# A change to a kernel

A Trainium2 kernel in Tile. Each change is traced through the code before it is run; then its result is given, and at the end why.

## The inputs

From the reference program:

~~~python
kernel_name = 'mk_adj_resnorm_d4_adj_256_8a2271'
~~~

The reference program's inputs, by name, type and shape:

~~~text
x: float32 [128, 64, 256]
adj: float32 [128, 64, 64]
nodemask: float32 [128, 64]
L0_gnn_W1: float32 [5, 256, 512]
L0_gnn_b1: float32 [5, 512]
L0_gnn_W2: float32 [5, 512, 256]
L0_gnn_b2: float32 [5, 256]
L0_gnn_fusion_w: float32 [5]
L1_gnn_W: float32 [256, 256]
L1_gnn_b: float32 [256]
L2_gnn_W: float32 [256, 256]
L2_gnn_conv_w: float32 [4]
L2_gnn_conv_b: float32 [1]
L3_gnn_weight: float32 [5, 256, 256]
L3_gnn_w_ih: float32 [768, 256]
L3_gnn_w_hh: float32 [768, 256]
L3_gnn_b_ih: float32 [768]
L3_gnn_b_hh: float32 [768]
~~~

## The kernel

This version passes the check below. Lines that stand in the diff are not repeated here, as marked.

~~~python
from contextlib import ExitStack
import numpy as np
import concourse.bass as bass
import concourse.tile as tile
from concourse import mybir
from concourse._compat import with_exitstack
F32 = mybir.dt.float32
AF = mybir.ActivationFunctionType
ALU = mybir.AluOpType
AX = mybir.AxisListType
PSUM = bass.MemoryType.PSUM
B, N, D, HID, L = 128, 64, 256, 512, 5
NG, NJ = 5, 25
GROUPS = [
    list(range(25)),
    [0, 1, 2, 3, 4, 5, 6, 7, 8],
    [0, 9, 10, 11, 12, 13, 14],
    [6, 7, 8, 12, 13, 14],
    [3, 4, 5, 9, 10, 11],
]
CB = 8
NCH = B // CB
NP = CB // 2
SB = 16
NS = B // SB
RUNS = [[(0, 25)], [(0, 9)], [(0, 1), (9, 6)], [(6, 3), (12, 3)], [(3, 3), (9, 3)]]
TILES = [(0, 4 * i, 4) for i in range(4)] + [(1, 8 * i, 8) for i in range(2)] + [(g, 0, SB) for g in (2, 3, 4)]
NT = len(TILES)
TROWS = [n * len(GROUPS[g]) for g, _, n in TILES]
TR = max(TROWS)
TOFF = [sum(TROWS[:t]) for t in range(NT)]
NC0 = sum(TROWS)
EPS_LN = 1e-5
@with_exitstack
def gnn_stack(
    ctx: ExitStack,
    tc: tile.TileContext,
    x: bass.AP,
    adj: bass.AP,
    maskT: bass.AP,
    w1: bass.AP,
    b1T: bass.AP,
    w2: bass.AP,
    b2: bass.AP,
    fusion_w: bass.AP,
    l1w: bass.AP,
    l1b: bass.AP,
    l2wT: bass.AP,
    conv_w: bass.AP,
    conv_b: bass.AP,
    wlT: bass.AP,
    wihT: bass.AP,
    whhT: bass.AP,
    bihT: bass.AP,
    bhhT: bass.AP,
    c_ident: bass.AP,
    c_pair: bass.AP,
    c_block0: bass.AP,
    c_eye0: bass.AP,
    out: bass.AP,
# ... lines 61 to 172 stand in the diff
        s = small.tile([p, n], F32, name=name + "s")
        nc.vector.tensor_add(s, v, z)
        r = small.tile([p, n], F32, name=name + "r")
        nc.gpsimd.tensor_tensor(r, s, mhalf[:p, :n], ALU.pow)
        o = small.tile([p, n], F32, name=name + "o")
        nc.vector.scalar_tensor_tensor(o, v, 0.0, r, op0=ALU.not_equal, op1=ALU.mult)
        return o
    def layernorm(y):
        st = small.tile([128, NP, 6], F32, name="st")
        mv = small.tile([128, NP, 2], F32, name="mv")
        for p in range(NP):
            nc.vector.bn_stats(st[:, p, :], y[:, p, :])
            nc.vector.bn_aggr(mv[:, p, :], st[:, p, :])
        ve = small.tile([128, NP], F32, name="ve")
        nc.vector.tensor_scalar(ve, mv[:, :, 1], EPS_LN, None, op0=ALU.add)
        rs = small.tile([128, NP], F32, name="rs")
        nc.gpsimd.tensor_tensor(rs, ve, mhalf[:, :NP], ALU.pow)
        for p in range(NP):
# ... lines 191 to 198 stand in the diff
                nc.tensor.matmul(
                    p[:, q * 128 : (q + 1) * 128], src[:, q, k * 128 : (k + 1) * 128], m[:, q, :], start=True, stop=True
                )
# ... lines 202 to 328 stand in the diff
        rdeg = small.tile([128, NP], F32, name="rdeg")
        nc.vector.tensor_scalar(rdeg, rsum, 1.0, None, op0=ALU.add)
        rinv = small.tile([128, NP], F32, name="rinv")
# ... lines 332 to 348 stand in the diff
        nc.vector.scalar_tensor_tensor(
            poly, p, cw[:, 3:4], cI[:, 2, None, :].to_broadcast([128, NP, 128]), op0=ALU.mult, op1=ALU.add
        )
        yield
        ag = gather(xt, AT1, "ag1")
        for k in (1, 0):
# ... lines 355 to 361 stand in the diff
            p = psum("pd").rearrange("p (q d) -> p q d", q=2)
            for h in range(2):
                q = 2 * u + h
                for k in range(2):
                    nc.tensor.matmul(
                        p[:, h, :], ag[:, k, q * 128 : (q + 1) * 128], L1W[:, k, :], start=k == 0, stop=k == 1
                    )
            nc.vector.tensor_add(xt[:, 2 * u : 2 * u + 2, :], p, xt[:, 2 * u : 2 * u + 2, :])
        nc.vector.tensor_add(xt, xt, l1bs[:, None, :].to_broadcast([128, NP, D]))
        layernorm(xt)
        yield
        ag = gather(xt, poly, "ag2")
        yield
        for u in range(NP // 2):
            p = psum("pd").rearrange("p (q d) -> p q d", q=2)
            for h in range(2):
                q = 2 * u + h
                for k in range(2):
# ... lines 380 to 386 stand in the diff
        layernorm(xt)
        state[c] = (xt, A01)
# ... lines 389 to 405 stand in the diff
                )
                for p, q, last in ((pn, 4 + j, True), (pr, j, False), (pz, 2 + j, False)):
                    for k in range(2):
# ... lines 409 to 444 stand in the diff
                    nc.tensor.transpose(p[:, q * 128 : (q + 1) * 128], hT[:, k, q * 128 : (q + 1) * 128], ident)
                pv = p.rearrange("p (q f) -> p q f", q=NP)
                f = slice(k * 128, (k + 1) * 128)
                if l < L - 1:
                    nc.scalar.copy(h[:, :, f], pv)
                else:
                    for q in range(NP):
                        nc.vector.scalar_tensor_tensor(
# ... lines 453 to 491 stand in the diff
    pair = np.repeat((b128[:, None] == np.arange(2)[None]).astype(np.float32), N, axis=1).reshape(128, 2, N)
    block = np.zeros((TR, 4, TR), np.float32)
    eye = np.zeros((TR, NT, NJ), np.float32)
    for t, (g, _, nb) in enumerate(TILES):
        graph = np.concatenate([np.repeat(np.arange(nb), n) for _, n in RUNS[g]])
        local = np.concatenate(
            [sum(m for _, m in RUNS[g][:i]) + np.tile(np.arange(n), nb) for i, (_, n) in enumerate(RUNS[g])]
        )
        r = TROWS[t]
        block[:r, min(g, 3), :r] = graph[:, None] == graph[None]
        eye[np.arange(r), t, local] = 1.0
    return {"ident": ident, "pair": pair, "block0": block, "eye0": eye}
def kernel(**inputs):
    import concourse.bacc as _bacc
    from concourse.bass_utils import run_bass_kernel_spmd as _run
    def columns(v, n):
        return np.asarray(v).reshape(n, 128).T
    given = {
        "x": inputs["x"],
        "adj": inputs["adj"],
        "maskT": columns(inputs["nodemask"], B // 2),
        "w1": inputs["L0_gnn_W1"],
        "b1T": columns(inputs["L0_gnn_b1"], NG * 4),
        "w2": inputs["L0_gnn_W2"],
        "b2": inputs["L0_gnn_b2"],
        "fusion_w": inputs["L0_gnn_fusion_w"],
        "l1w": inputs["L1_gnn_W"],
        "l1b": inputs["L1_gnn_b"],
        "l2wT": np.asarray(inputs["L2_gnn_W"]).T,
        "conv_w": inputs["L2_gnn_conv_w"],
        "conv_b": inputs["L2_gnn_conv_b"],
        "wlT": np.asarray(inputs["L3_gnn_weight"]).transpose(0, 2, 1),
        "wihT": np.asarray(inputs["L3_gnn_w_ih"]).T,
        "whhT": np.asarray(inputs["L3_gnn_w_hh"]).T,
        "bihT": columns(inputs["L3_gnn_b_ih"], 6),
        "bhhT": columns(inputs["L3_gnn_b_hh"], 6),
    }
    given.update({f"c_{k}": v for k, v in _constants().items()})
    nc = _bacc.Bacc("TRN2", target_bir_lowering=False, num_devices=1)
    arrays, args = {}, {}
    for name, v in given.items():
        a = np.ascontiguousarray(v)
        arrays[f"in_{name}_dram"] = a
        args[name] = nc.dram_tensor(f"in_{name}_dram", a.shape, mybir.dt.from_np(a.dtype), kind="ExternalInput").ap()
    args["out"] = nc.dram_tensor("out_0_dram", (B, N, D), F32, kind="ExternalOutput").ap()
    with tile.TileContext(nc) as tc:
        gnn_stack(tc, **args)
    r = _run(nc, [arrays], core_ids=[0])
    return r.results[0]["out_0_dram"]
~~~

## The check

Each version is built for the chip and then run in the instruction-level simulator with its race detector on. The run must end, and the outputs must be finite and agree with the reference within bounds. A version can fail by a data race, a semaphore race, a deadlock, NaN or inf, wrong values, a read of memory that it has not written, or a refusal by the build. The simulator fills memory that was never written with NaN and refuses most reads of bytes that still belong to an earlier tile. Tile gives a tile its slot at its first write; tiles of one tag take their slots in the order in which the code first writes them, while other ready work may be reordered; a deadlock over slots is found when the kernel is built.

## Change 1, to the kernel above

~~~diff
--- before.py
+++ after.py
@@ -61,112 +61,14 @@
 ):
     nc = tc.nc
     wp = ctx.enter_context(tc.tile_pool(name="wp", bufs=1))
-    work = ctx.enter_context(tc.tile_pool(name="work", bufs=1))
-    small = ctx.enter_context(tc.tile_pool(name="small", bufs=2))
-    pg = ctx.enter_context(tc.tile_pool(name="pg", bufs=4, space=PSUM))
-    pt = ctx.enter_context(tc.tile_pool(name="pt", bufs=4, space=PSUM))
-    def const(src, shape, name, eng=None):
-        t = wp.tile(shape, F32, name=name)
+    small = ctx.enter_context(tc.tile_pool(name="small", bufs=4))
+    dram = ctx.enter_context(tc.tile_pool(name="dram", bufs=1, space=bass.MemoryType.DRAM))
+    def const(src, shape, name, eng=None, pool=wp):
+        t = pool.tile(shape, F32, name=name)
         (eng or nc.sync).dma_start(t, src)
         return t
-    def spread(src, n, name, p=128):
-        return const(bass.AP(tensor=src.tensor, offset=src.offset, ap=[[0, p], [1, n]]), [p, n], name)
-    def psum(name):
-        return pt.tile([128, 512], F32, tag="pt", name=name)
-    xv = x.rearrange("(c p two) n d -> c (two n) p d", p=NP, two=2)
-    av = adj.rearrange("(c p two) n m -> c (two n) p m", p=NP, two=2)
-    ov = out.rearrange("(c p two) n d -> c (two n) p d", p=NP, two=2)
-    def load(c):
-        a64 = work.tile([128, NP, N], F32, name="a64", bufs=2)
-        nc.sync.dma_start(a64, av[c])
-        xt = work.tile([128, NP, D], F32, name="xt", bufs=3)
-        nc.sync.dma_start(xt, xv[c])
-        return a64, xt
-    a0 = [wp.tile([TR, NT, NJ], F32, name=f"a0_{i}") for i in range(2)]
-    for t in a0:
-        nc.vector.memset(t, 0.0)
-    A0 = wp.tile([TR, NT, TR], F32, name="A0")
-    nc.gpsimd.memset(A0, 0.0)
-    def load0(s):
-        xg = work.tile([TR, NT, D], F32, name="xg", bufs=1)
-        for t, (g, b0, nb) in enumerate(TILES):
-            b = slice(s * SB + b0, s * SB + b0 + nb)
-            row = 0
-            for f, n in RUNS[g]:
-                rows = slice(row, row + nb * n)
-                row += nb * n
-                col = 0
-                for fc, m in RUNS[g]:
-                    nc.sync.dma_start(a0[s % 2][rows, t, col : col + m], adj[b, f : f + n, fc : fc + m])
-                    col += m
-                nc.sync.dma_start(xg[rows, t, :], x[b, f : f + n, :])
-        return a0[s % 2], xg
-    loaded0 = {0: load0(0)}
-    loaded = {0: load(0), 1: load(1)}
-    ident = const(c_ident, [128, 128], "ident", nc.scalar)
-    pair = const(c_pair, [128, 2, N], "pair", nc.scalar)
-    eye0 = const(c_eye0, [TR, NT, NJ], "eye0", nc.scalar)
-    block0 = const(c_block0, [TR, 4, TR], "block0", nc.scalar)
-    b1 = const(b1T, [128, NG * 4], "b1", nc.scalar)
-    W1 = wp.tile([128, NG, 2, HID], F32, name="W1")
-    W2 = wp.tile([128, NG, 4, D], F32, name="W2")
-    for g in range(NG):
-        nc.scalar.dma_start(W1[:, g], w1[g].rearrange("(k p) e -> p k e", p=128))
-        nc.gpsimd.dma_start(W2[:, g], w2[g].rearrange("(k p) e -> p k e", p=128))
-    b2 = const(b2.rearrange("g (k p) -> p (g k)", p=128), [128, NG * 2], "b2")
-    fw = spread(fusion_w, NG, "fw")
-    cw = spread(conv_w, 4, "cw")
-    cb = spread(conv_b, 1, "cb")
-    l1bs = spread(l1b, D, "l1bs")
-    L1W = const(l1w.rearrange("(k p) e -> p k e", p=128), [128, 2, D], "L1W")
-    L2W = const(l2wT.rearrange("(k p) e -> p k e", p=128), [128, 2, D], "L2W")
-    WHH = const(whhT.rearrange("(k p) e -> p k e", p=128), [128, 2, 3 * D], "WHH", nc.gpsimd)
-    bih = const(bihT, [128, 6], "bih")
-    bhh = const(bhhT, [128, 6], "bhh")
-    mask = const(maskT, [128, B // 2], "mask")
-    mhalf = wp.tile([128, NT], F32, name="mhalf")
-    nc.vector.memset(mhalf, -0.5)
-    brz = wp.tile([128, 4], F32, name="brz")
-    nc.vector.tensor_add(brz, bih[:, 0:4], bhh[:, 0:4])
-    fm = small.tile([128, 1], F32, name="fm")
-    nc.vector.tensor_reduce(fm, fw, AX.X, ALU.max, negate=True)
-    fe = small.tile([128, NG], F32, name="fe")
-    nc.scalar.activation(fe, fw, AF.Exp, bias=fm)
-    fs = small.tile([128, 1], F32, name="fs")
-    nc.vector.reduce_sum(fs, fe, axis=AX.X)
-    fr = small.tile([128, 1], F32, name="fr")
-    nc.vector.reciprocal(fr, fs)
-    gw = wp.tile([128, NG], F32, name="gw")
-    nc.vector.tensor_scalar(gw, fe, fr, None, op0=ALU.mult)
-    gb2 = wp.tile([128, NG, 2], F32, name="gb2")
-    nc.vector.tensor_mul(gb2, b2.rearrange("p (g k) -> p g k", k=2), gw[:, :, None].to_broadcast([128, NG, 2]))
-    fusedT = wp.tile([128, 2, SB, N], F32, name="fusedT")
-    nc.gpsimd.memset(fusedT, 0.0)
-    cI = wp.tile([128, 3, 128], F32, name="cI")
-    for k in range(3):
-        nc.vector.tensor_scalar(cI[:, k, :], ident, cw[:, k : k + 1], None, op0=ALU.mult)
-    V = wp.tile([128, L, 2, 3 * D], F32, name="V")
-    def fold():
-        ih, wl = [], []
-        for q in range(3):
-            t = work.tile([128, 2, D], F32, tag="ew", name=f"ih{q}", bufs=7)
-            nc.gpsimd.dma_start(t, wihT[:, q * D : (q + 1) * D].rearrange("(k p) e -> p k e", p=128))
-            ih.append(t)
-        for l in range(L):
-            t = work.tile([128, 2, D], F32, tag="ew", name=f"wl{l}", bufs=7)
-            nc.gpsimd.dma_start(t, wlT[l].rearrange("(k p) e -> p k e", p=128))
-            wl.append(t)
-        yield
-        for l in range(L):
-            for j in range(2):
-                for q in range(3):
-                    p = psum("pf")
-                    for k in range(2):
-                        nc.tensor.matmul(
-                            p[:, :D], wl[l][:, k, j * 128 : (j + 1) * 128], ih[q][:, k, :], start=k == 0, stop=k == 1
-                        )
-                    nc.vector.tensor_copy(V[:, l, j, q * D : (q + 1) * D], p[:, :D])
-            yield
+    def spread(src, n, name, pool=wp):
+        return const(bass.AP(tensor=src.tensor, offset=src.offset, ap=[[0, 128], [1, n]]), [128, n], name, pool=pool)
     def inv_sqrt(v, n, p, name):
         z = small.tile([p, n], F32, name=name + "z")
         nc.vector.tensor_scalar(z, v, 0.0, None, op0=ALU.is_equal)
@@ -191,8 +93,268 @@
             nc.vector.tensor_scalar(
                 y[:, p, :], y[:, p, :], mv[:, p, 0:1], rs[:, p : p + 1], op0=ALU.subtract, op1=ALU.mult
             )
-    def gather(src, m, name):
-        a = work.tile([128, 2, NP * 128], F32, tag="ag", name=name, bufs=1)
+    def interleave(*gens):
+        gens = list(gens)
+        while gens:
+            for g in list(gens):
+                try:
+                    next(g)
+                except StopIteration:
+                    gens.remove(g)
+    xv = x.rearrange("(c p two) n d -> c (two n) p d", p=NP, two=2)
+    av = adj.rearrange("(c p two) n m -> c (two n) p m", p=NP, two=2)
+    ov = out.rearrange("(c p two) n d -> c (two n) p d", p=NP, two=2)
+    mhalf = wp.tile([128, NT], F32, name="mhalf")
+    nc.vector.memset(mhalf, -0.5)
+    x1 = [dram.tile([128, NP, D], F32, name=f"x1_{c}") for c in range(NCH)]
+    with ExitStack() as c0:
+        w0 = c0.enter_context(tc.tile_pool(name="w0", bufs=1))
+        work = c0.enter_context(tc.tile_pool(name="work0", bufs=1))
+        pt = c0.enter_context(tc.tile_pool(name="pt0", bufs=8, space=PSUM))
+        def psum(name):
+            return pt.tile([128, 512], F32, tag="pt", name=name)
+        a0 = [w0.tile([TR, NT, NJ], F32, name=f"a0_{i}") for i in range(2)]
+        for t in a0:
+            nc.vector.memset(t, 0.0)
+        A0 = w0.tile([TR, NT, TR], F32, name="A0")
+        nc.gpsimd.memset(A0, 0.0)
+        def load0(s):
+            xg = work.tile([TR, NT, D], F32, name="xg", bufs=2)
+            for t, (g, b0, nb) in enumerate(TILES):
+                b = slice(s * SB + b0, s * SB + b0 + nb)
+                row = 0
+                for f, n in RUNS[g]:
+                    rows = slice(row, row + nb * n)
+                    row += nb * n
+                    col = 0
+                    for fc, m in RUNS[g]:
+                        nc.sync.dma_start(a0[s % 2][rows, t, col : col + m], adj[b, f : f + n, fc : fc + m])
+                        col += m
+                    nc.sync.dma_start(xg[rows, t, :], x[b, f : f + n, :])
+            xt = []
+            for c in (2 * s, 2 * s + 1):
+                t = work.tile([128, NP, D], F32, name="xt0", bufs=4)
+                nc.sync.dma_start(t, xv[c])
+                xt.append(t)
+            return a0[s % 2], xg, xt
+        loaded = {0: load0(0)}
+        ident = const(c_ident, [128, 128], "ident", nc.scalar)
+        eye0 = const(c_eye0, [TR, NT, NJ], "eye0", nc.scalar, w0)
+        block0 = const(c_block0, [TR, 4, TR], "block0", nc.scalar, w0)
+        b1 = const(b1T, [128, NG * 4], "b1", nc.scalar, w0)
+        W1 = w0.tile([128, NG, 2, HID], F32, name="W1")
+        W2 = w0.tile([128, NG, 4, D], F32, name="W2")
+        for g in range(NG):
+            nc.scalar.dma_start(W1[:, g], w1[g].rearrange("(k p) e -> p k e", p=128))
+            nc.gpsimd.dma_start(W2[:, g], w2[g].rearrange("(k p) e -> p k e", p=128))
+        b2c = const(b2.rearrange("g (k p) -> p (g k)", p=128), [128, NG * 2], "b2", pool=w0)
+        fw = spread(fusion_w, NG, "fw", w0)
+        fm = small.tile([128, 1], F32, name="fm")
+        nc.vector.tensor_reduce(fm, fw, AX.X, ALU.max, negate=True)
+        fe = small.tile([128, NG], F32, name="fe")
+        nc.scalar.activation(fe, fw, AF.Exp, bias=fm)
+        fs = small.tile([128, 1], F32, name="fs")
+        nc.vector.reduce_sum(fs, fe, axis=AX.X)
+        fr = small.tile([128, 1], F32, name="fr")
+        nc.vector.reciprocal(fr, fs)
+        gw = w0.tile([128, NG], F32, name="gw")
+        nc.vector.tensor_scalar(gw, fe, fr, None, op0=ALU.mult)
+        gb2 = w0.tile([128, NG, 2], F32, name="gb2")
+        nc.vector.tensor_mul(gb2, b2c.rearrange("p (g k) -> p g k", k=2), gw[:, :, None].to_broadcast([128, NG, 2]))
+        F = w0.tile([128, 2, SB, N], F32, name="fusedT")
+        nc.gpsimd.memset(F, 0.0)
+        ready = {}
+        def prep(s):
+            a, xg, xt = loaded.pop(s)
+            ae = work.tile([TR, NT, NJ], F32, name="ae", bufs=1)
+            nc.vector.tensor_add(ae, a, eye0)
+            deg = small.tile([TR, NT], F32, name="deg")
+            nc.vector.tensor_reduce(deg, ae, AX.X, ALU.add)
+            dinv = inv_sqrt(deg, NT, TR, "d0")
+            nc.vector.tensor_mul(ae, ae, dinv[:, :, None].to_broadcast([TR, NT, NJ]))
+            yield
+            for ts, r, nb, n, m in ((slice(0, 4), 100, 4, 25, 0), (slice(4, 6), 72, 8, 9, 1)):
+                w = ts.stop - ts.start
+                nc.vector.tensor_mul(
+                    A0[:r, ts, :r].rearrange("p t (b n) -> p t b n", n=n),
+                    ae[:r, ts, None, :n].to_broadcast([r, w, nb, n]),
+                    block0[:r, None, m, :r].rearrange("p t (b n) -> p t b n", n=n).to_broadcast([r, w, nb, n]),
+                )
+            for t in range(6, NT):
+                r, m, o, c = TROWS[t], 2 if t == 6 else 3, 0, 0
+                for _, n in RUNS[TILES[t][0]]:
+                    nc.vector.tensor_mul(
+                        A0[:r, t, o : o + SB * n].rearrange("p (b n) -> p b n", n=n),
+                        ae[:r, t, None, c : c + n].to_broadcast([r, SB, n]),
+                        block0[:r, m, o : o + SB * n].rearrange("p (b n) -> p b n", n=n),
+                    )
+                    o, c = o + SB * n, c + n
+            yield
+            AT = work.tile([TR, NT, TR], F32, name="AT0", bufs=2)
+            for t0 in range(0, NT, 4):
+                n = min(4, NT - t0)
+                p = psum("pT")[:TR, : n * TR].rearrange("p (t n) -> p t n", t=n)
+                for t in range(n):
+                    nc.tensor.transpose(p[:, t, :], A0[:, t0 + t, :], ident[:TR, :TR])
+                nc.vector.tensor_mul(
+                    AT[:, t0 : t0 + n, :], p, dinv[:, t0 : t0 + n, None].to_broadcast([TR, n, TR])
+                )
+            yield
+            ag0 = work.tile([128, 2, NC0], F32, name="ag0", bufs=2)
+            half = TOFF[4]
+            for ts, o, w in ((range(4), 0, half), (range(4, NT), half, NC0 - half)):
+                for k in range(2):
+                    p = psum("pa0")
+                    for t in ts:
+                        r = TROWS[t]
+                        nc.tensor.matmul(
+                            p[:, TOFF[t] - o : TOFF[t] - o + r], xg[:r, t, k * 128 : (k + 1) * 128], AT[:r, t, :r],
+                            start=True, stop=True,
+                        )
+                    nc.scalar.copy(ag0[:, k, o : o + w], p[:, :w])
+                yield
+            ready[s] = AT, ag0, xt
+        def groups(s):
+            AT, ag0, xt = ready.pop(s)
+            hgs, s2s = {}, {}
+            def at(g):
+                ts = [t for t in range(NT) if TILES[t][0] == g]
+                return ts, TOFF[ts[0]], sum(TROWS[t] for t in ts)
+            def hidden(g):
+                _, o, w = at(g)
+                hg = work.tile([128, 4, w], F32, name="hg0" if g == 0 else "hg", bufs=1 if g == 0 else 2)
+                for e in range(4):
+                    p = psum("ph")[:, :w]
+                    for k in range(2):
+                        nc.tensor.matmul(
+                            p, W1[:, g, k, e * 128 : (e + 1) * 128], ag0[:, k, o : o + w], start=k == 0, stop=k == 1
+                        )
+                    nc.scalar.activation(hg[:, e, :], p, AF.Relu, bias=b1[:, g * 4 + e : g * 4 + e + 1])
+                hgs[g] = hg
+            def support(g):
+                ts, o, w = at(g)
+                hg, s2 = hgs.pop(g), []
+                for u in range(0, len(ts), 2):
+                    tu = ts[u : u + 2]
+                    p = psum("ps").rearrange("p (t d) -> p t d", t=2)
+                    r = TROWS[tu[0]]
+                    for h, t in enumerate(tu):
+                        for e in range(4):
+                            nc.tensor.matmul(
+                                p[:r, h, :], hg[:, e, TOFF[t] - o : TOFF[t] - o + r], W2[:, g, e, :],
+                                start=e == 0, stop=e == 3,
+                            )
+                    sv = work.tile([TR, 2, D], F32, name="s2", bufs=3)
+                    nc.scalar.copy(sv[:r, : len(tu), :], p[:r, : len(tu), :])
+                    s2 += [sv[:r, h, :] for h in range(len(tu))]
+                s2s[g] = s2
+            def add(g):
+                ts, o, w = at(g)
+                s2 = s2s.pop(g)
+                z = None if g == 0 else work.tile([128, 2, 144], F32, name="z0", bufs=2)
+                for k in range(2):
+                    p = psum("po")[:, :w]
+                    for u, t in enumerate(ts):
+                        r = TROWS[t]
+                        nc.tensor.matmul(
+                            p[:, TOFF[t] - o : TOFF[t] - o + r], s2[u][:, k * 128 : (k + 1) * 128], AT[:r, t, :r],
+                            start=True, stop=True,
+                        )
+                    nc.scalar.activation(
+                        F[:, k, :, 0:NJ] if g == 0 else z[:, k, :w],
+                        p.rearrange("p (b n) -> p b n", n=NJ) if g == 0 else p,
+                        AF.Relu, bias=gb2[:, g, k : k + 1], scale=gw[:, g : g + 1],
+                    )
+                if g:
+                    o = 0
+                    for f, n in RUNS[g]:
+                        v = F[:, :, :, f : f + n]
+                        nc.vector.tensor_add(v, v, z[:, :, o : o + SB * n].rearrange("p k (b n) -> p k b n", n=n))
+                        o += SB * n
+            for i in range(NG + 2):
+                for f, g in ((hidden, i), (support, i - 1), (add, i - 2)):
+                    if 0 <= g < NG:
+                        f(g)
+                        yield
+            ready[s, "x"] = xt
+        def residual(s):
+            for c, xt in zip((2 * s, 2 * s + 1), ready.pop((s, "x"))):
+                for t in range(NP // 2):
+                    p = psum("pse").rearrange("p (q d) -> p q d", q=2)
+                    for h in range(2):
+                        b = (c % 2) * CB + 4 * t + 2 * h
+                        for k in range(2):
+                            nc.tensor.transpose(
+                                p[:, h, k * 128 : (k + 1) * 128], F[:, k, b : b + 2, :].rearrange("p b n -> p (b n)"),
+                                ident,
+                            )
+                    nc.vector.tensor_add(xt[:, 2 * t : 2 * t + 2, :], p, xt[:, 2 * t : 2 * t + 2, :])
+                yield
+                layernorm(xt)
+                nc.sync.dma_start(x1[c], xt)
+                yield
+        for _ in prep(0):
+            pass
+        for s in range(NS):
+            beside = []
+            if s:
+                beside.append(residual(s - 1))
+            if s + 1 < NS:
+                loaded[s + 1] = load0(s + 1)
+                beside.append(prep(s + 1))
+            interleave(*beside, groups(s))
+        interleave(residual(NS - 1))
+    work = ctx.enter_context(tc.tile_pool(name="work", bufs=1))
+    pg = ctx.enter_context(tc.tile_pool(name="pg", bufs=4, space=PSUM))
+    pt = ctx.enter_context(tc.tile_pool(name="pt", bufs=4, space=PSUM))
+    def psum(name):
+        return pt.tile([128, 512], F32, tag="pt", name=name)
+    def load(c):
+        a64 = work.tile([128, NP, N], F32, name="a64", bufs=4)
+        nc.sync.dma_start(a64, av[c])
+        xt = work.tile([128, NP, D], F32, name="xt", bufs=6)
+        nc.sync.dma_start(xt, x1[c])
+        return a64, xt
+    loaded = {0: load(0), 1: load(1)}
+    pair = const(c_pair, [128, 2, N], "pair", nc.scalar)
+    cw = spread(conv_w, 4, "cw")
+    cb = spread(conv_b, 1, "cb")
+    l1bs = spread(l1b, D, "l1bs")
+    L1W = const(l1w.rearrange("(k p) e -> p k e", p=128), [128, 2, D], "L1W")
+    L2W = const(l2wT.rearrange("(k p) e -> p k e", p=128), [128, 2, D], "L2W")
+    WHH = const(whhT.rearrange("(k p) e -> p k e", p=128), [128, 2, 3 * D], "WHH", nc.gpsimd)
+    bih = const(bihT, [128, 6], "bih")
+    bhh = const(bhhT, [128, 6], "bhh")
+    mask = const(maskT, [128, B // 2], "mask")
+    brz = wp.tile([128, 4], F32, name="brz")
+    nc.vector.tensor_add(brz, bih[:, 0:4], bhh[:, 0:4])
+    cI = wp.tile([128, 3, 128], F32, name="cI")
+    for k in range(3):
+        nc.vector.tensor_scalar(cI[:, k, :], ident, cw[:, k : k + 1], None, op0=ALU.mult)
+    V = wp.tile([128, L, 2, 3 * D], F32, name="V")
+    def fold():
+        ih, wl = [], []
+        for q in range(3):
+            t = work.tile([128, 2, D], F32, tag="ew", name=f"ih{q}", bufs=12)
+            nc.gpsimd.dma_start(t, wihT[:, q * D : (q + 1) * D].rearrange("(k p) e -> p k e", p=128))
+            ih.append(t)
+        for l in range(L):
+            t = work.tile([128, 2, D], F32, tag="ew", name=f"wl{l}", bufs=12)
+            nc.gpsimd.dma_start(t, wlT[l].rearrange("(k p) e -> p k e", p=128))
+            wl.append(t)
+        yield
+        for l in range(L):
+            for j in range(2):
+                for q in range(3):
+                    p = psum("pf")
+                    for k in range(2):
+                        nc.tensor.matmul(
+                            p[:, :D], wl[l][:, k, j * 128 : (j + 1) * 128], ih[q][:, k, :], start=k == 0, stop=k == 1
+                        )
+                    nc.vector.tensor_copy(V[:, l, j, q * D : (q + 1) * D], p[:, :D])
+                yield
+    def gather(src, m, name, tag="ag"):
+        a = work.tile([128, 2, NP * 128], F32, tag=tag, name=name, bufs=3 if tag == "agg" else 2)
         for k in range(2):
             p = psum("pa")
             for q in range(NP):
@@ -202,127 +364,15 @@
             nc.scalar.copy(a[:, k, :], p)
         return a
     state = {}
-    def front0(s):
-        a, xg = loaded0.pop(s)
-        F = fusedT
-        ae = work.tile([TR, NT, NJ], F32, name="ae", bufs=1)
-        nc.vector.tensor_add(ae, a, eye0)
-        deg = small.tile([TR, NT], F32, name="deg")
-        nc.vector.tensor_reduce(deg, ae, AX.X, ALU.add)
-        dinv = inv_sqrt(deg, NT, TR, "d0")
-        nc.vector.tensor_mul(ae, ae, dinv[:, :, None].to_broadcast([TR, NT, NJ]))
-        A = A0
-        for ts, r, nb, n, m in ((slice(0, 4), 100, 4, 25, 0), (slice(4, 6), 72, 8, 9, 1)):
-            w = ts.stop - ts.start
-            nc.vector.tensor_mul(
-                A[:r, ts, :r].rearrange("p t (b n) -> p t b n", n=n),
-                ae[:r, ts, None, :n].to_broadcast([r, w, nb, n]),
-                block0[:r, None, m, :r].rearrange("p t (b n) -> p t b n", n=n).to_broadcast([r, w, nb, n]),
-            )
-        for t in range(6, NT):
-            r, m, o, c = TROWS[t], 2 if t == 6 else 3, 0, 0
-            for _, n in RUNS[TILES[t][0]]:
-                nc.vector.tensor_mul(
-                    A[:r, t, o : o + SB * n].rearrange("p (b n) -> p b n", n=n),
-                    ae[:r, t, None, c : c + n].to_broadcast([r, SB, n]),
-                    block0[:r, m, o : o + SB * n].rearrange("p (b n) -> p b n", n=n),
-                )
-                o, c = o + SB * n, c + n
-        yield
-        AT = work.tile([TR, NT, TR], F32, name="AT0", bufs=1)
-        for t0 in range(0, NT, 4):
-            n = min(4, NT - t0)
-            p = psum("pT")[:TR, : n * TR].rearrange("p (t n) -> p t n", t=n)
-            for t in range(n):
-                nc.tensor.transpose(p[:, t, :], A[:, t0 + t, :], ident[:TR, :TR])
-            nc.vector.tensor_mul(
-                AT[:, t0 : t0 + n, :], p, dinv[:, t0 : t0 + n, None].to_broadcast([TR, n, TR])
-            )
-        yield
-        ag0 = work.tile([128, 2, NC0], F32, name="ag0", bufs=1)
-        half = TOFF[4]
-        for k in range(2):
-            for ts, o, w in ((range(4), 0, half), (range(4, NT), half, NC0 - half)):
-                p = psum("pa0")
-                for t in ts:
-                    r = TROWS[t]
-                    nc.tensor.matmul(
-                        p[:, TOFF[t] - o : TOFF[t] - o + r], xg[:r, t, k * 128 : (k + 1) * 128], AT[:r, t, :r],
-                        start=True, stop=True,
-                    )
-                nc.scalar.copy(ag0[:, k, o : o + w], p[:, :w])
-            yield
-        for g in range(NG):
-            ts = [t for t in range(NT) if TILES[t][0] == g]
-            o, w = TOFF[ts[0]], sum(TROWS[t] for t in ts)
-            hg = work.tile([128, 4, w], F32, name="hg0" if g == 0 else "hg", bufs=1 if g == 0 else 2)
-            for e in range(4):
-                p = psum("ph")[:, :w]
-                for k in range(2):
-                    nc.tensor.matmul(
-                        p, W1[:, g, k, e * 128 : (e + 1) * 128], ag0[:, k, o : o + w], start=k == 0, stop=k == 1
-                    )
-                nc.scalar.activation(hg[:, e, :w], p, AF.Relu, bias=b1[:, g * 4 + e : g * 4 + e + 1])
-                if g == 0 and e == 1:
-                    yield
-            yield
-            s2 = []
-            for u in range(0, len(ts), 2):
-                tu = ts[u : u + 2]
-                p = psum("ps").rearrange("p (t d) -> p t d", t=2)
-                r = TROWS[tu[0]]
-                for h, t in enumerate(tu):
-                    for e in range(4):
-                        nc.tensor.matmul(
-                            p[:r, h, :], hg[:, e, TOFF[t] - o : TOFF[t] - o + r], W2[:, g, e, :],
-                            start=e == 0, stop=e == 3,
-                        )
-                sv = work.tile([TR, 2, D], F32, name="s2", bufs=2)
-                nc.scalar.copy(sv[:r, : len(tu), :], p[:r, : len(tu), :])
-                s2 += [sv[:r, h, :] for h in range(len(tu))]
-            yield
-            z = None if g == 0 else work.tile([128, 2, 144], F32, name="z0", bufs=1)
-            for k in range(2):
-                p = psum("po")[:, :w]
-                for u, t in enumerate(ts):
-                    r = TROWS[t]
-                    nc.tensor.matmul(
-                        p[:, TOFF[t] - o : TOFF[t] - o + r], s2[u][:, k * 128 : (k + 1) * 128], AT[:r, t, :r],
-                        start=True, stop=True,
-                    )
-                nc.scalar.activation(
-                    F[:, k, :, 0:NJ] if g == 0 else z[:, k, :w],
-                    p.rearrange("p (b n) -> p b n", n=NJ) if g == 0 else p,
-                    AF.Relu, bias=gb2[:, g, k : k + 1], scale=gw[:, g : g + 1],
-                )
-            if g:
-                o = 0
-                for f, n in RUNS[g]:
-                    v = F[:, :, :, f : f + n]
-                    nc.vector.tensor_add(v, v, z[:, :, o : o + SB * n].rearrange("p k (b n) -> p k b n", n=n))
-                    o += SB * n
-            yield
-    def front(c):
+    def mid(c):
         a64, xt = loaded.pop(c)
-        F = fusedT
-        for t in range(NP // 2):
-            p = psum("pse").rearrange("p (q d) -> p q d", q=2)
-            for h in range(2):
-                b = (c % 2) * CB + 4 * t + 2 * h
-                for k in range(2):
-                    nc.tensor.transpose(
-                        p[:, h, k * 128 : (k + 1) * 128], F[:, k, b : b + 2, :].rearrange("p b n -> p (b n)"), ident
-                    )
-            nc.vector.tensor_add(xt[:, 2 * t : 2 * t + 2, :], p, xt[:, 2 * t : 2 * t + 2, :])
-        layernorm(xt)
-        yield
-        Ab = work.tile([128, NP, 128], F32, name="Ab", bufs=1)
+        Ab = work.tile([128, NP, 128], F32, name="Ab", bufs=2)
         nc.vector.tensor_mul(
             Ab.rearrange("p q (b m) -> p q b m", b=2),
             a64[:, :, None, :].to_broadcast([128, NP, 2, N]),
             pair[:, None, :, :].to_broadcast([128, NP, 2, N]),
         )
-        A01 = work.tile([128, NP, 128], F32, name="A01", bufs=2)
+        A01 = work.tile([128, NP, 128], F32, name="A01", bufs=4)
         nc.vector.tensor_scalar(A01, Ab, 0.0, None, op0=ALU.not_equal)
         rsum = small.tile([128, NP], F32, name="rsum")
         nc.vector.tensor_reduce(rsum, a64, AX.X, ALU.add)
@@ -332,17 +382,17 @@
         nc.vector.tensor_scalar(rinv, rsum, 1e-9, None, op0=ALU.add)
         nc.vector.reciprocal(rinv, rinv)
         dinv1 = inv_sqrt(rdeg, NP, 128, "d1")
-        A1 = work.tile([128, NP, 128], F32, name="A1", bufs=1)
+        A1 = work.tile([128, NP, 128], F32, name="A1", bufs=2)
         nc.vector.tensor_add(A1, Ab, ident[:, None, :].to_broadcast([128, NP, 128]))
         nc.vector.tensor_mul(A1, A1, dinv1[:, :, None].to_broadcast([128, NP, 128]))
         nc.vector.tensor_mul(Ab, Ab, rinv[:, :, None].to_broadcast([128, NP, 128]))
         yield
-        AT1 = work.tile([128, NP, 128], F32, name="AT1", bufs=1)
+        AT1 = work.tile([128, NP, 128], F32, name="AT1", bufs=2)
         p = psum("pT1").rearrange("p (q n) -> p q n", q=NP)
         for q in range(NP):
             nc.tensor.transpose(p[:, q, :], A1[:, q, :], ident)
         nc.vector.tensor_mul(AT1, p, dinv1[:, :, None].to_broadcast([128, NP, 128]))
-        poly = work.tile([128, NP, 128], F32, tag="poly", name="poly3", bufs=2)
+        poly = work.tile([128, NP, 128], F32, tag="poly", name="poly3", bufs=4)
         p = psum("pT2").rearrange("p (q n) -> p q n", q=NP)
         for q in range(NP):
             nc.tensor.transpose(p[:, q, :], Ab[:, q, :], ident)
@@ -355,7 +405,7 @@
             p = psum("pp").rearrange("p (q n) -> p q n", q=NP)
             for q in range(NP):
                 nc.tensor.matmul(p[:, q, :], Ab[:, q, :], poly[:, q, :], start=True, stop=True)
-            poly = work.tile([128, NP, 128], F32, tag="poly", name=f"poly{k}", bufs=2)
+            poly = work.tile([128, NP, 128], F32, tag="poly", name=f"poly{k}", bufs=4)
             nc.vector.tensor_add(poly, p, cI[:, k, None, :].to_broadcast([128, NP, 128]))
         yield
         for u in range(NP // 2):
@@ -380,7 +430,7 @@
                     nc.tensor.matmul(
                         p[:, h, :], ag[:, k, q * 128 : (q + 1) * 128], L2W[:, k, :], start=k == 0, stop=k == 1
                     )
-            v = work.tile([128, 2, D], F32, name="v", bufs=1)
+            v = work.tile([128, 2, D], F32, name="v", bufs=2)
             nc.scalar.activation(v, p, AF.Identity, bias=cb)
             nc.vector.scalar_tensor_tensor(v, v, 0.2, v, op0=ALU.mult, op1=ALU.max)
             nc.vector.tensor_add(xt[:, 2 * u : 2 * u + 2, :], v, xt[:, 2 * u : 2 * u + 2, :])
@@ -389,17 +439,16 @@
         yield
     def back(c):
         xt, A01 = state.pop(c)
-        hT = work.tile([128, 2, NP * 128], F32, tag="hT", name="hT", bufs=2)
+        hT = work.tile([128, 2, NP * 128], F32, tag="hT", name="hT", bufs=4)
         for k in range(2):
             p = psum("pT3")
             for q in range(NP):
                 nc.tensor.transpose(p[:, q * 128 : (q + 1) * 128], xt[:, q, k * 128 : (k + 1) * 128], ident)
             nc.scalar.copy(hT[:, k, :], p)
-        h = xt
+        agg = gather(xt, A01, "agg", "agg")
         yield
         for l in range(L):
-            agg = work.tile([128, 2, NP * 128], F32, tag="agg", name="agg", bufs=2)
-            hn = work.tile([128, 2, NP * 128], F32, tag="hT", name="hn", bufs=2)
+            hn = work.tile([128, 2, NP * 128], F32, tag="hT", name="hn", bufs=4)
             for j in range(2):
                 pr, pz, pn, pi = (
                     pg.tile([128, NP * 128], F32, tag="pg", name=f"p{s}") for s in ("r", "z", "n", "i")
@@ -409,36 +458,28 @@
                         nc.tensor.matmul(
                             p, WHH[:, k, q * 128 : (q + 1) * 128], hT[:, k, :], start=k == 0, stop=last and k == 1
                         )
-                if j == 0:
-                    for k in range(2):
-                        p = psum("pm")
-                        for q in range(NP):
-                            nc.tensor.matmul(
-                                p[:, q * 128 : (q + 1) * 128], h[:, q, k * 128 : (k + 1) * 128], A01[:, q, :],
-                                start=True, stop=True,
-                            )
-                        nc.scalar.copy(agg[:, k, :], p)
                 for p, q, first in ((pr, j, False), (pi, 4 + j, True), (pz, 2 + j, False)):
                     for k in range(2):
                         nc.tensor.matmul(
                             p, V[:, l, k, q * 128 : (q + 1) * 128], agg[:, k, :], start=first and k == 0, stop=k == 1
                         )
-                r = work.tile([128, NP * 128], F32, tag="ew", name="r", bufs=7)
+                r = work.tile([128, NP * 128], F32, tag="ew", name="r", bufs=12)
                 nc.scalar.activation(r, pr, AF.Sigmoid, bias=brz[:, j : j + 1])
                 nc.vector.scalar_tensor_tensor(r, pn, bhh[:, 4 + j : 5 + j], r, op0=ALU.add, op1=ALU.mult)
                 nc.vector.tensor_add(r, pi, r)
-                n = work.tile([128, NP * 128], F32, tag="ew", name="n", bufs=7)
+                n = work.tile([128, NP * 128], F32, tag="ew", name="n", bufs=12)
                 nc.scalar.activation(n, r, AF.Tanh, bias=bih[:, 4 + j : 5 + j])
-                z = work.tile([128, NP * 128], F32, tag="ew", name="zg", bufs=7)
+                z = work.tile([128, NP * 128], F32, tag="ew", name="zg", bufs=12)
                 nc.scalar.activation(z, pz, AF.Sigmoid, bias=brz[:, 2 + j : 3 + j])
-                d = work.tile([128, NP * 128], F32, tag="ew", name="d", bufs=7)
+                d = work.tile([128, NP * 128], F32, tag="ew", name="d", bufs=12)
                 nc.vector.tensor_sub(d, hT[:, j, :], n)
                 nc.vector.tensor_mul(d, d, z)
                 nc.vector.tensor_add(hn[:, j, :], d, n)
-                yield
+                if j == 0:
+                    yield
             hT = hn
             if l < L - 1:
-                h = work.tile([128, NP, D], F32, name="h", bufs=1)
+                h = work.tile([128, NP, D], F32, name="h", bufs=2)
             for k in range(2):
                 p = psum("pT4")
                 for q in range(NP):
@@ -453,39 +494,22 @@
                             xt[:, q, f], pv[:, q, :], mask[:, c * NP + q : c * NP + q + 1], xt[:, q, f],
                             op0=ALU.mult, op1=ALU.add,
                         )
+            if l < L - 1:
+                agg = gather(h, A01, "agg", "agg")
             yield
         layernorm(xt)
         nc.sync.dma_start(ov[c], xt)
-        yield
-    def interleave(*gens):
-        gens = list(gens)
-        while gens:
-            for g in list(gens):
-                try:
-                    next(g)
-                except StopIteration:
-                    gens.remove(g)
-    def take(gen, n):
-        for _ in range(n):
-            yield next(gen, None)
-    def both(*gens):
-        for g in gens:
-            yield from g
-    interleave(front0(0), fold())
-    interleave(front(0))
-    half = None
-    for c in range(NCH):
-        s = c // 2 + 1
-        if c + 2 < NCH:
-            loaded[c + 2] = load(c + 2)
-        if c % 2 == 0:
-            if s < NS:
-                loaded0[s] = load0(s)
-                half = front0(s)
-            beside = both(front(c + 1), take(half, 10) if s < NS else ())
-        else:
-            beside = both(half, front(c + 1)) if s < NS else ()
-        interleave(back(c), iter(beside))
+    interleave(mid(0), mid(1), fold())
+    for u in range(0, NCH, 2):
+        nxt = []
+        for c in (u + 2, u + 3):
+            if c < NCH:
+                loaded[c] = load(c)
+                nxt.append(mid(c))
+        a, b = back(u), back(u + 1)
+        next(a)
+        next(a)
+        interleave(b, a, *nxt)
 def _constants():
     ident = np.eye(128, dtype=np.float32)
     b128 = np.arange(128) // N
~~~

### Trace

1. The diff, in order.
- Header: `small` goes to bufs=4. A DRAM pool `dram` is new, and `const`/`spread` gain `pool`.
- `interleave` and `mhalf` move up. `x1` is 16 DRAM tiles.
- New first phase under `c0`: pools `w0`, `work0`, `pt0` (8 PSUM slots), with `load0`, `prep`, `groups`, `residual`. Tags are xg 2, xt0 4, ae 1, AT0 2, ag0 2, hg0 1, hg 2, s2 3, z0 2.
- After `c0` closes: `work`, `pg` (4), `pt` (4), with `load` reading `x1`, the remaining constants and `fold`. `ew` goes to 12.
- `gather` takes a tag (ag 2, agg 3). `front0` goes and `front` becomes `mid`.
- `back`: the `pm` block is replaced by `gather` ahead of each layer. hT 4, h 2, with yields moved.
- The driver runs two chunks at a time.

2. Space. Does phase one fit in about 212,992 bytes per partition?
- NT=9, TR=112, NC0=848.
- `wp` over the whole kernel: V 30,720, WHH 6,144, L1W and L2W 4,096, cI 1,536, l1bs 1,024, ident and pair 1,024, small items about 480. That is about 45,000.
- `small` is about 3,500.
- `w0`: W1 and W2 40,960, fusedT 8,192, A0 4,032, the rest about 4,900. That is about 58,000.
- `work0`: 18,432+16,384+928+8,064+13,568+6,400+4,608+6,144+2,304 = 76,832.
- Phase one totals about 183,400.
- Phase two `work` is 4,096+24,576+24,576+8,192+12,288+4,096+8,192+4,096+4,096+8,192+4,096+16,384+8,192 = 131,072, about 180,000 in all.
- PSUM is 8 banks, then 4+4. Both phases fit.

3. Names. Does any closure see the wrong pool?
- `work`, `pt`, `psum` and `loaded` are rebound after the `with` block. Every phase-one generator is exhausted by then: `interleave(residual(NS - 1))` is the last call.
- `ident` and `mhalf` sit in `wp`, so they outlive `c0`. `eye0`, `block0`, `b1`, `fw` and `gw` sit in `w0` and are read only there.
- The x1 tiles have distinct names, as `a0_{i}` has in a bufs=1 pool where both tiles stay live.

4. Order in phase one. `groups(s)` writes the single `F` while `residual(s-1)` reads it in the same `interleave`. Can new data be traced ahead of old reads?
- `residual` reads F in its steps 1 (batches 0–7) and 3 (batches 8–15).
- `groups` runs hidden0; hidden1, support0; hidden2, support1, add0. The first F write is step 6.
- Each round runs the residual first, so both reads are traced before the write, and Tile orders the write after them. For s=7 the same rounds hold without `prep`; the final residual runs alone.
- Columns 25–63 come from the memset and are never written otherwise. Columns 0–24 are overwritten by g=0 before the adds.

5. `prep` and its hand-over.
- `prep(s+1)` ends inside iteration s and sets `ready[s+1]`; `groups` pops it next iteration. `ready[s, "x"]` is set at the end of `groups`, and `residual` pops it lazily one iteration later.
- AT0 and ag0 with two slots: the tile of s+2 is written in iteration s+1, after `groups(s)` ended.
- a0 alternates. `load0(2)` writes `a0[0]`, which `prep(0)` read earlier.
- A0 is rebuilt after the earlier transposes, into the same cells, with the rest zeroed by memset. Rows past r have degree 0; `inv_sqrt` gives 0 there by the `not_equal` factor, without NaN.
- ag0 halves are 400 and 448 columns, each below 512.

6. s2 with 3 slots. support0 takes two, support1 takes the third, add0 reads the first two, and support2 takes a freed one. The peak is 3. For hg with 2: hidden1, hidden2, support1, then hidden3 reuses the first. For hg0, support0(s) precedes hidden0(s+1). Each closes in program order.

7. xt0 with 4 slots. Is there a slot deadlock?
- Iteration 0 loads tiles #2 and #3. Iteration 1 calls `load0(2)` before `interleave`, so #4 and #5 want a slot while #0 and #1 wait for `residual(0)`, which is traced later. The load therefore depends on code after it.
- A cycle would need `residual(0)` to depend on #4. It needs F of groups(0), xt0 #0 and #1, `pt0` slots, `small` tiles and the x1 stores. None of those waits for #4; its first reader is `residual(2)`.
- Within `work0` the order rule binds only tiles of one tag: #4 before #5. The x1 store sits on the same `nc.sync` queue, but it is ready work and may be placed ahead of the blocked load, because slots are given while scheduling.
- The same holds at the middle trip s=4 (tiles of 5 wait on residual(3)) and at s=6, the last load. No cycle follows, only lost prefetch.

8. DRAM hand-over. `nc.sync.dma_start(x1[c], xt)` writes all of [128, NP, D], and `nc.sync.dma_start(xt, x1[c])` reads all of it. The Trainium skill says that DMAs on one queue are not ordered and that the completion semaphore is what orders them. x1 comes from a tile pool, so Tile records write-then-read on it and emits the wait. This tile is not doubtful. The store also counts as an accessor of xt0, so the slot is not freed early.

9. Pool change-over. `work`, `pg` and `pt` reuse the bytes and banks of closed pools. All uses of the old tiles are traced before, so releases precede the new first writes without a backward edge.

10. `mid` pairs.
- ag with 2: both ag1 in round 3, read in round 4; both ag2 in round 5, read in round 6.
- poly with 4: #0 and #1 are poly3. a takes #2 and #3 after reading #0 and #2; b takes #4 and #5 in slots freed by #0 and by #1 or #2. a's final #3 survives to round 5.
- Ab, A1 and AT1 have two for two. A01 with 4: two for `back`, two for `mid`. xt with 6 exceeds the four live.

11. `back` pairs. `a` is advanced two steps.
- hT: a.hT0, a.hn0, b.hT0, b.hn0. a.hn1 in round 2 comes after a's j=1 of layer 0 in round 1 ended the reads of a.hT0. The peak is four.
- agg: one per chunk. The next `gather` comes after both j's V matmuls, so three suffice.
- ew: fold's 8 tiles end before `back`; each j uses four that die in its step.
- pg: four per j, all read inside the step.
- At l=4 no gather follows, and h is not allocated.

12. Values in `back`. The removed block multiplied `h[:, q, k*128…]` by `A01[:, q, :]` into agg; `gather` issues the same matmul. Layer 0 takes xt, later layers take h after its copies. The accumulation flags of pr, pz, pn and pi are unchanged, each in its own bank, so no group clears another's bits. `V` is complete before the first `back`.

13. Weighing. The riskiest new access is the xt0 load that waits on later-traced work. It closes because `residual(s-1)` reads nothing that load produces. Next comes x1, closed by its being a tile. No fault is found that is met on any schedule, so the forecast is a pass, with some doubt left on the xt0 slot order.

Verdict before the run: it passes the check (chance of passing: 83 in 100).

### Result

The version passed the check. It also gave the right result on a Trainium2 chip.

## Why change 1 passed

A near version deadlocked:

~~~text
DeadlockException: Deadlock detected!
Tile Ab_2996 (needed by I-2997, InstTensorTensor from kernel.py::370) is waiting for a slot of tag 'Ab' (without tag= or offset=, a tile's tag is its name) of pool 'work' (bufs=1); all of that tag's slots are held by Ab_2973.
Tile a64_4597 (needed by I-4598, InstDMACopy from kernel.py::314) is waiting for a slot of tag 'a64' (without tag= or offset=, a tile's tag is its name) of pool 'work' (bufs=3); all of that tag's slots are held by a64_2942, a64_3397, a64_3401.
[cut]
~~~

From that version to this one (the hunks that bear on the fault; 4 others are left out):

~~~diff
--- before.py
+++ after.py
@@ -311,5 +311,5 @@
         return pt.tile([128, 512], F32, tag="pt", name=name)
     def load(c):
-        a64 = work.tile([128, NP, N], F32, name="a64", bufs=3)
+        a64 = work.tile([128, NP, N], F32, name="a64", bufs=4)
         nc.sync.dma_start(a64, av[c])
         xt = work.tile([128, NP, D], F32, name="xt", bufs=6)
@@ -367,5 +367,5 @@
     def mid(c):
         a64, xt = loaded.pop(c)
-        Ab = work.tile([128, NP, 128], F32, name="Ab", bufs=1)
+        Ab = work.tile([128, NP, 128], F32, name="Ab", bufs=2)
         nc.vector.tensor_mul(
             Ab.rearrange("p q (b m) -> p q b m", b=2),
~~~

The place most easily broken is `interleave(mid(0), mid(1), fold())`: the second `mid` starts before the first has finished with its `Ab`. `Ab = work.tile([128, NP, 128], F32, name="Ab", bufs=2)` gives each its own slot.

The near version had `bufs=1`. The message has `Ab_2996` waiting while `Ab_2973` holds the only slot; likely these belong to `mid(1)` and `mid(0)`. `Ab_2973` is freed only after the `pp` matmuls of its `mid`. Those write PSUM tiles of tag `pt`, traced after the second `mid`'s `pT1`, which transposes `A1`, built from the waiting `Ab`. The stated rule that tiles of one tag are first written in code order thus closes a cycle; tag `poly` closes another, as `poly3` of the second `mid` precedes `poly1` of the first.

The `a64` line likely follows: the stuck `mid` keeps its `a64`, so a later load finds three slots held. Whether `bufs=3` for `a64` would build with two `Ab` slots is not run.

`Ab` with `bufs=1` also stood in the earlier passing kernel. There `interleave(front(0))` ran alone and `both(...)` ran one `front` at a time beside `back`, so two were never open together. The rule comes from the check's text, the held slots from the message.

The trace in hindsight. The forecast was right. Step 10 touches the deciding line with "Ab, A1 and AT1 have two for two", which is correct, but it never says that one `Ab` slot would cycle through the order of tags `pt` and `poly`. Step 13 ranks the `xt0` load as riskiest, while the near version broke at `Ab`. Step 7 rests on a guess about how the builder places a blocked load against the `x1` store on one queue, and step 9 on a guess about releases of closed pools. The result settles both doubts for this build, and the chip run confirms the `x1` hand-over of step 8 in that run. Recounting gives 76,832 and 131,072 bytes, as stated.

To carry over. When a change interleaves two instances of a generator that used to run one at a time, check every one-slot tile that lives across a yield: follow its last reader through the first-write order of the shared tags, PSUM included.
